# A change to a kernel

A Trainium2 kernel in raw Bass. Each change is traced through the code before it is run; then its result is given, and at the end why.

## The inputs

The reference program's inputs, by name, type and shape:

~~~text
L0_attn_x: float32 [1, 2048, 128]
L0_attn_q_w: float32 [128, 128]
L0_attn_k_w: float32 [128, 128]
L0_attn_v_w: float32 [128, 128]
L0_attn_o_w: float32 [128, 128]
L0_attn_o_b: float32 [128]
L0_attn_unity_scale: float32 []
L0_ffn_W_exp: float32 [128, 512]
L0_ffn_b_exp: float32 [512]
L0_ffn_up_weights: float32 [9, 256, 2, 2]
L0_ffn_up_bias: float32 [512]
L0_ffn_down_weights: float32 [9, 256, 2, 2]
L0_ffn_W_con: float32 [512, 128]
L0_ffn_b_con: float32 [128]
L0_ffn_down_bias: float32 [128]
~~~

## The kernel

This version passes the check below. Parts that the changes do not touch are left out, as marked.

~~~python
from contextlib import ExitStack
import numpy as np
import concourse.bass as bass
from concourse import mybir
F32 = mybir.dt.float32
I32 = mybir.dt.int32
BF16 = mybir.dt.bfloat16
ACT = mybir.ActivationFunctionType
ALU = mybir.AluOpType
AX = mybir.AxisListType
P = 128
S = 2048
NT = S // P
QB = 512
NB = S // QB
TB = QB // P
HID = 512
NC = HID // P
STAGES = 9
NH = 16
D = 8
G = 4
NG = NH // G
STRIDE = 4
LOCAL = 8
KEYS = S // STRIDE
NCH = KEYS // P
PARTS = 3
PROD = PARTS * PARTS * D
ROWS = PROD + PARTS
UPN = NC * (2 ** STAGES // NC * 2 - 2)
MIX = 2 * NC
NEAR = 2 * MIX + UPN
SLOT_LOADS = PARTS + 3
W = 64
WIN = 3 * (W + 2 * LOCAL) // 4
WSTEP = 3 * W // 4
PADK = 3 * LOCAL // 4
LK = 3 * S // 4 + 32
TK = 3 * P // 4
BW = (TB - 1) * TK + P
VC = 32
V1 = D + 1
VSW = 3 * V1
VLW = 2 * V1
XLW = 3 * S // 4 + 16
BIG = -1.0e30
EPS = 1e-5
SAFE = 40.0
SC = 2 * QB
NSTEP = 9
def program(nc, x, q_w, k_w, v_w, o_w, o_b, unity, w_exp_t, b_exp, up_near, up_far, up_b, dn_w, w_con, b_con, dn_b,
            ident, identb, mask_k, mask_q, head_sel, ones_s, ones_l, zeros_q, out):
    x_t = x[0].rearrange("(t p) f -> p t f", p=P)
    out_t = out[0].rearrange("(t p) f -> p t f", p=P)
    ctx = ExitStack()
    with ctx:
        def sb(name, shape, dt=F32):
            return ctx.enter_context(nc.sbuf_tensor(name, shape, dt))
        def sem(name):
            return ctx.enter_context(nc.semaphore(name))
        q_st = nc.dram_tensor("q_parts", [NB, PARTS, PARTS, P, QB], BF16, kind="Internal").ap()
        ks_st = nc.dram_tensor("k_strided_parts", [NCH, PARTS, P, P], BF16, kind="Internal").ap()
        kl_st = nc.dram_tensor("k_local_parts", [PARTS, P, LK], BF16, kind="Internal").ap()
        m_st = nc.dram_tensor("neg_max_by_query", [PARTS, NB, NH * TB, P], BF16, kind="Internal").ap()
        X = sb("resid", [P, NT, P])
        XN = sb("xnorm", [P, 2, TB, P])
        XT = sb("xnorm_t", [P, QB])
        GH = sb("gelu_h", [P, NC, QB])
        UPW = sb("up_folded", [P, HID])
        PRO = sb("prologue_or_parts", [P, 2 * NEAR + 2 * HID])
        WUP = PRO[:, 0:NEAR]
        WDN = PRO[:, NEAR:2 * NEAR]
        WUF = PRO[:, 2 * NEAR:2 * NEAR + HID]
        WT = PRO[:, 2 * NEAR + HID:2 * NEAR + 2 * HID].rearrange("p (c d) -> p c d", c=NC)
        DNW = sb("down_folded", [P, NC, P])
        WCON = sb("w_con_sb", [P, NC, P])
        ARENA = sb("probs_all", [P, 10 * SC])
        BEX = sb("b_exp_sb", [P, NC])
        UBC = sb("up_bias_sb", [P, NC])
        BUP = sb("bias_up", [P, NC])
        KUP = sb("up_mix", [P, NC, NC])
        KDN = sb("down_mix", [P, NC, NC])
        KU = sb("up_mixed", [P, NC, NC])
        XB = sb("minus_mean_rstd", [P, TB])
        ONE = sb("ones", [P, P])
        YB = sb("ffn_bias", [P, 2, P])
        OBB = sb("o_bias", [P, P])
        STAT = sb("stats", [P, NT, 6])
        MV = sb("mean_var", [P, NT, 2])
        VE = sb("var_eps", [P, NT])
        RS = sb("rstd", [P, NT])
        ID = sb("ident_sb", [P, P])
        IDB = sb("identb_sb", [P, P], BF16)
        MK = sb("mask_k_sb", [P, TB + 2, W])
        MQ = sb("mask_q_sb", [P, NT, WIN], BF16)
        QW = sb("q_w_sb", [P, P])
        KW = sb("k_w_sb", [P, P])
        VW = sb("v_w_sb", [P, P])
        OW = sb("o_w_sb", [P, P])
        UN = sb("unity_sb", [P, 1])
        SG = sb("sigm", [P, 4])
        QK = [ARENA[:, o:o + 2 * QB] for o in (12 * QB, 14 * QB)]
        QKR = ARENA[:, 16 * QB:18 * QB]
        LASTP = sb("last_parts", [P, 3 * QB])
        QKP = [t[:, o:o + 3 * QB].bitcast(BF16).rearrange("p (i s) -> p i s", i=PARTS) for t, o in ((PRO, 0), (PRO, 3 * QB), (PRO, 0), (LASTP, 0))]
        SOF, LOF = QB, QB + P
        VS = sb("v_strided", [P, NCH, NH * VSW + VC - VLW])
        VL = sb("v_local", [P, NT, NH * VLW + VC - VLW])
        ZB = sb("zerosb", [P, LK - PADK - 3 * S // 4], BF16)
        XN2 = sb("xnorm2", [P, TB, P])
        XT2 = sb("xnorm2_t", [P, QB])
        XTS = sb("xnorm2_t_strided", [P, NB, P])
        XTL = sb("xnorm2_t_local", [P, XLW])
        RSN = sb("rstd_tmp", [P, NT])
        SQ = sb("squares", [P, 2 * QB], BF16)
        HS = sb("head_sel_sb", [P, 32], BF16)
        NM = sb("norms", [64, NB])
        NX = sb("norms_max", [64, 1])
        FLT = sb("bound_row", [1, 64])
        FLP = sb("bound_products", [1, NH + 1])
        FLAG = sb("bounded", [1, 1], mybir.dt.int32)
        KS = sb("k_strided", [ROWS, NCH, NH, P], BF16)
        QS = sb("q_slots", [ROWS, NG, G, QB], BF16)
        KL = sb("k_local", [ROWS, NG, G, BW], BF16)
        PE_ = ARENA[:, 0:8 * SC].rearrange("p (a h c q) -> p a h c q", a=2, h=G, c=2)
        PL = ARENA[:, 8 * SC:9 * SC].rearrange("p (h t q) -> p h t q", h=G, t=TB)
        OS = sb("o_sb", [P, QB // 2])
        RD = sb("rden", [P, 2, G, 2])
        CT = sb("ctx_rows", [P, TB, P])
        CTT = sb("ctx_t", [P, QB])
        MXS = sb("max_strided", [P, NH, TB])
        MXL = sb("max_local", [P, NH, TB])
        MX = sb("neg_max", [P, NH, TB])
        MT = sb("neg_max_t", [NH * TB, P])
        MR = sb("neg_max_rest", [NH * TB, P])
        MP = sb("neg_max_parts", [NH * TB, PARTS, P], BF16)
        PS = ctx.enter_context(nc.psum_tensor("ps", [P, 8, 512], F32))
# ... lines 139 to 165 left out
        xb_ready = sem("xb_ready")
        table = sem("table")
        ln_step = sem("ln_step")
        xn_ready = sem("xn_ready")
        xt_ps = sem("xt_ps")
        xt_ready = sem("xt_ready")
        h_ps = sem("h_ps")
        g_ready = sem("g_ready")
        y_ps = sem("y_ps")
        y_done = sem("y_done")
        r_ready = sem("r_ready")
        x_out = sem("x_out")
        qx_ready = sem("qx_ready")
        qt_ps = sem("qt_ps")
        qt_ready = sem("qt_ready")
        qkv_ps = sem("qkv_ps")
        qk_ready = sem("qk_ready")
        v_ready = sem("v_ready")
        split = sem("split")
# ... lines 185 to 222 left out
        def levels(n, at):
            out, size = [], n
            while size <= NC * HID:
                out.append(ARENA[:, at:at + size])
                at += size
                size *= 2
            return out
        UPB = [WUP[:, 2 * MIX:2 * MIX + 2 * NC]] + levels(4 * NC, 0)
        WCM = ARENA[:, 2 * NC * HID:3 * NC * HID].rearrange("p (o j d) -> p o j d", o=NC, j=NC)
        DNB = [WDN[:, 2 * MIX:2 * MIX + 2 * NC]] + levels(4 * NC, 3 * NC * HID)[:STAGES - 3]
        def pairs_of(b):
            return range(max(0, TB * b - 1), TB * b + TB - (b < NB - 1))
        last_splits = [(NB - 2, 0), (NB - 1, 0), (NB - 2, 1), (NB - 2, 2), (NB - 1, 1), (NB - 1, 2)]
        def split_seen(b, part):
            return 4 * b + 4 if b < NB - 2 else 4 * (NB - 2) + 4 * last_splits.index((b, part)) + 4
        block = ctx.enter_context(nc.Block())
        @block.sync
        def _(sp):
            sp.dma_start(X[:, 0:TB, :], x_t[:, 0:TB, :]).then_inc(ld_x[0], 16)
            sp.dma_start(WDN[:, :], dn_w).then_inc(ld_dn, 16)
            sp.dma_start(WUP[:, :], up_near).then_inc(ld_up, 16)
            sp.dma_start(WCON[:, :, :], w_con.rearrange("(c p) d -> p c d", p=P)).then_inc(ld_wc, 16)
            sp.dma_start(X[:, TB:NT, :], x_t[:, TB:NT, :]).then_inc(ld_x[1], 16)
            sp.dma_start(QW[:, :], q_w).then_inc(ld_c, 16)
            sp.dma_start(KW[:, :], k_w).then_inc(ld_c, 16)
# ... lines 248 to 263 left out
            def write_strided(b):
                sp.wait_ge(split, split_seen(b, 0))
                sp.dma_start(ks_st[b].rearrange("j p k -> p j k"), QKP[b][:, :, SOF:LOF]).then_inc(ks_out[b], 16)
            def load_strided(b):
                sp.wait_ge(ks_out[b], 16)
                for i in range(PARTS):
                    sp.dma_start(KS[i * PARTS * D:(i + 1) * PARTS * D, b, :, :].rearrange("r h k -> r (h k)"),
                                 ks_st[b].rearrange("j (d h) k -> (j d) (h k)", h=NH)).then_inc(ld_ks[b], 16)
            def write_local(b):
                sp.wait_ge(split, split_seen(b, 1))
                sp.dma_start(kl_st[:, :, PADK + 3 * P * b:PADK + 3 * P * (b + 1)].rearrange("j p k -> p j k"),
                             QKP[b][:, :, LOF:2 * QB]).then_inc(kl_out[b], 16)
            def write_q(b):
                sp.wait_ge(split, split_seen(b, 2))
                for j in range(PARTS):
                    sp.dma_start(q_st[b, :, j].rearrange("i p s -> p i s"), QKP[b][:, :, 0:QB]).then_inc(q_out[b], 16)
            def load_q(it, g, done):
                src = q_st[it].rearrange("i j (d h) s -> (i j d) h s", h=NH)[:, G * g:G * (g + 1), :]
                sp.dma_start(QS[0:PROD, g, :, :], src).then_inc(done, 16)
            def load_k(it, g, done):
                keys = kl_st.rearrange("j (d h) s -> (j d) h s", h=NH)[:, G * g:G * (g + 1), it * 3 * P:it * 3 * P + BW]
                for i in range(PARTS):
                    sp.dma_start(KL[i * PARTS * D:(i + 1) * PARTS * D, g, :, :], keys).then_inc(done, 16)
            def load_max(it, g, done):
                sp.dma_start(QS[PROD:ROWS, g, :, :],
                             m_st[:, it, G * g * TB:(G * g + G) * TB, :].rearrange("i (h t) c -> i h (t c)", h=G)
                             ).then_inc(done, 16)
            def load_ones(it, g):
                hs = slice(G * g, G * g + G)
                sp.dma_start(KL[PROD:ROWS, g, :, :], ones_l[:, hs, it * 3 * P:it * 3 * P + BW]).then_inc(ld_q[g], 16)
            for g in range(NG):
# ... lines 295 to 345 left out
            for b in range(NB):
                sp.wait_ge(q_out[b], 16 * PARTS)
            for it in range(1, NB):
                for g in range(NG):
                    sp.wait_ge(o_ps, NG * (it - 1) + g + 1)
                    load_q(it, g, ld_q[g])
                    load_k(it, g, ld_q[g])
                    load_max(it, g, ld_q[g])
                    load_ones(it, g)
            for b in range(NB):
                sp.wait_ge(y_done, NB + b + 1)
                sp.dma_start(out_t[:, b * TB:(b + 1) * TB, :], X[:, b * TB:(b + 1) * TB, :]).then_inc(x_out, 16)
            sp.wait_ge(x_out, 16 * NB)
        @block.gpsimd
        def _(pool):
            pool.memset(ZB[:, :], 0.0).then_inc(zero_set, 1)
            pool.memset(XTL[:, 0:PADK], 0.0).then_inc(xtl_zero, 1)
            pool.memset(XTL[:, PADK + 3 * S // 4:XLW], 0.0).then_inc(xtl_zero, 1)
            pool.memset(VS[:, :, :], 0.0).then_inc(v_zero, 1)
            pool.memset(VL[:, :, :], 0.0).then_inc(v_zero, 1)
            pool.wait_ge(v_zero, 2)
            pool.memset(VS[:, :, 0:NH * VSW].rearrange("p c (h k) -> p c h k", h=NH)[:, :, :, V1 + D:V1 + D + 1], 1.0).then_inc(v_ones, 1)
            for r in range(2):
                pool.wait_ge(v_ones, r + 1)
                pool.memset(VL[r * W:(r + 1) * W, :, 0:NH * VLW].rearrange("p t (h k) -> p t h k", h=NH)[:, :, :, r * V1 + D:r * V1 + D + 1],
                            1.0).then_inc(v_ones, 1)
        @block.tensor
        def _(pe):
            def transpose_block(b):
                pe.wait_ge(xn_ready, b + 1)
                if b:
                    pe.wait_ge(xt_ready, b)
                for t in range(TB):
                    mm = pe.transpose(PS[:, 0, t * P:(t + 1) * P], XN[:, b % 2, t, :], ID[:, :])
                mm.then_inc(xt_ps, 1)
            def ffn_up(b, chunks=range(NC)):
                pe.wait_ge(xt_ready, b + 1)
                if 2 <= b < NB:
                    pe.wait_ge(qk_ready, 3 * (b - 1))
                for c in chunks:
                    if 2 <= b < NB and c == 2:
                        pe.wait_ge(v_ready, 3 * (b - 1))
                    if b % NB:
                        pe.wait_ge(g_ready, NC * (b - 1) + c + 1)
                    pe.matmul(PS[:, 1 + c, :], UPW[:, c * P:(c + 1) * P], XT[:, :], start=True, stop=True).then_inc(h_ps, 1)
# ... lines 391 to 416 left out
            ffn_up(0)
            def ffn_down(b):
                if b == 0:
                    pe.wait_ge(dnw_sb, 1)
                pe.wait_ge(g_ready, NC * (b + 1))
                if b % NB:
                    pe.wait_ge(y_done, b)
                for t in range(TB):
                    for c in range(NC):
                        mm = pe.matmul(PS[:, 5, t * P:(t + 1) * P], GH[:, c, t * P:(t + 1) * P], DNW[:, c, :],
                                       start=(c == 0), stop=(c == NC - 1))
                mm.then_inc(y_ps, 1)
            def turn_rows(b):
                pe.wait_ge(qx_ready, b + 1)
                if b:
                    pe.wait_ge(qt_ready, b)
                for t in range(TB):
                    natural = PS[:, 6, :].rearrange("p (a t r q) -> p a r t q", a=2, t=2, r=2)[:, t // 2, t % 2]
                    mm = pe.transpose(natural, XN2[:, t, :], ID[:, :])
                mm.then_inc(qt_ps, 1)
            def qkv(b):
                if b:
                    pe.wait_ge(qk_ready, 3 * b)
                    pe.wait_ge(v_ready, 3 * b)
                strided = PS[:, 2, 0:P] if b < NB - 1 else PS[:, 0, 0:P]
                pe.wait_ge(qtr_part, b + 1)
                pe.matmul(strided, KW[:, :], XTS[:, b, :], start=True, stop=True).then_inc(qkv_ps, 1)
# ... lines 444 to 455 left out
            def norm_sums(b):
                pe.wait_ge(sq_done, b + 1)
                if b:
                    pe.wait_ge(nm_step, b)
                for c in range(2):
                    mm = pe.matmul(PS[32 * c:32 * c + 32, 7, :], HS[:, :], SQ[:, QB * c:QB * (c + 1)], start=True, stop=True,
                                   skip_group_check=True)
                mm.then_inc(nm_ps, 1)
            def keep_clock(bank, n):
                for _ in range(n):
                    pe.matmul(PS[:, bank, :], UPW[:, 0:P], XT[:, :], start=True, stop=True)
            for b in range(NB + 1):
                if 0 < b < NB:
                    ffn_up(b)
                    if b < NB - 1:
                        transpose_block(b + 1)
                if b == NB:
                    skip_hint = pe.mark_branch_hint_location()
                    keep_clock(0, 2)
                if b:
                    turn_rows(b - 1)
                if b >= 2:
                    norm_sums(b - 2)
                if b < NB:
                    ffn_down(b)
                if b == 0:
                    transpose_block(1)
                if b:
                    qkv(b - 1)
            def first_score(k, h):
                pe.wait_ge(ld_ks[k // 2], 16 * PARTS)
                return pe.matmul(PS[:, 2 * k + h, :], KS[:, k // 2, 2 * (k % 2) + h, :], QS[:, 0, 2 * (k % 2) + h, :], start=True, stop=True)
            pe.wait_ge(ld_q[0], 16 * SLOT_LOADS)
            pe.wait_ge(qk_ready, 3 * NB)
# ... lines 490 to 501 left out
            with nc.body("pe_large_bound", valid_engines=[pe.engine]):
                for b in range(NB):
                    pe.wait_ge(ld_ks[b], 16 * PARTS)
                for it in range(NB):
                    pe.wait_ge(ld_mq, 16 * (PARTS + 1) * NG * (it + 1))
                    for t in range(TB):
                        for j in range(NG + 1):
                            n = 5 * TB * it + 5 * t + j
                            if n >= 2:
                                pe.wait_ge(mx_red, n - 1)
                            if n == 20 * it and it:
                                pe.wait_ge(mt_step, 5 * it)
                            half = 4 * (n % 2)
                            if j < NG:
                                for h in range(G):
                                    mm = pe.matmul(PS[:, half + h, :], QS[0:PROD, j, h, t * P:(t + 1) * P],
                                                   KS[0:PROD, :, G * j + h, :], start=True, stop=True)
                            else:
                                for c in range(2):
                                    pe.matmul(PS[:, half + c, 0:8 * WIN], IDB[:, :],
# ... lines 522 to 543 left out
            def scores(it, g, s):
                k = NSTEP * g + s
                if it or k >= 3:
                    pe.wait_ge(p_ready, NSTEP * NG * it + k - 2 if k >= 3 else NSTEP * NG * it)
                b0 = 2 * (k % 3)
                if s < 8:
# ... lines 550 to 576 left out
            def values_local(it, g):
                n = NG * it + g
                pe.wait_ge(pl_ready, n + 1)
                for t in range(TB):
                    for h in range(G):
                        at = VLW * (G * g + h)
                        mm = pe.matmul(PS[VC * h:VC * (h + 1), 6 + n % 2, t * W:(t + 1) * W], VL[:, TB * it + t, at:at + VC],
                                       PL[:, h, t, :], start=False, stop=True, skip_group_check=True)
                mm.then_inc(o_ps, 1)
            def turn(it, g):
                n = NG * it + g
                pe.wait_ge(o_sb, n + 1)
                for t in range(2):
                    mm = pe.transpose(PS[:, 6 + n % 2, QB // 2 + t * P:QB // 2 + (t + 1) * P], OS[:, t * P:(t + 1) * P], ID[:, :])
                mm.then_inc(ot_ps, 1)
            def ctx_turn(it):
                pe.wait_ge(o_ctx, 2 * NG * (it + 1))
                for t in range(TB):
                    mm = pe.transpose(PS[:, 7, t * P:(t + 1) * P], CT[:, t, :], ID[:, :])
                mm.then_inc(ct_ps, 1)
            def project(it):
                pe.wait_ge(ct_sb, it + 1)
                for t in range(TB):
                    mm = pe.matmul(PS[:, 7, t * P:(t + 1) * P], CTT[:, t * P:(t + 1) * P], OW[:, :], start=True, stop=True)
                mm.then_inc(op_ps, 1)
            for it in range(NB):
                for g in range(NG):
                    before = (it, g - 1) if g else (it - 1, NG - 1) if it else None
                    pe.wait_ge(ld_q[g], 16 * SLOT_LOADS * (it + 1))
                    for s in range(NSTEP):
# ... lines 607 to 618 left out
                        if s == 7 and it and g == 0:
                            ctx_turn(it - 1)
                        if s == 8 and it and g == 0:
                            project(it - 1)
            values(NB - 1, NG - 1, 3)
# ... lines 624 to 636 left out
        def _(act):
# ... lines 638 to 644 left out
            def operand(b):
                act.wait_ge(xt_ps, b + 1)
                if b:
                    act.wait_ge(h_ps, NC * b)
                act.activation(XT[:, :], PS[:, 0, :], ACT.Copy).then_inc(xt_ready, 1)
            def gelu(b):
                for c in range(NC):
                    act.wait_ge(h_ps, NC * b + c + 1)
                    if b and c == 0:
                        act.wait_ge(y_ps, b)
                    if b == 0 and c == 0:
                        act.wait_ge(bup_set, 1)
                    act.activation(GH[:, c, :], PS[:, 1 + c, :], ACT.Gelu, bias=BUP[:, c:c + 1]).then_inc(g_ready, 1)
            def squares(b):
                act.wait_ge(qk_ready, 3 * b + 3)
                if b:
                    act.wait_ge(nm_ps, b)
                act.activation(SQ[:, :], QK[b % 2], ACT.Square).then_inc(sq_done, 1)
            def qkv(b):
# ... lines 664 to 672 left out
                if b >= 2:
                    act.wait_ge(split, 4 * (b - 1))
                act.wait_ge(qkv_ps, 4 * b + (1 if b == NB - 1 else 2))
                act.activation(sk, PS[:, 2, 0:P] if b < NB - 1 else PS[:, 0, 0:P], ACT.Copy).then_inc(qk_ready, 1)
                act.wait_ge(qkv_ps, 4 * b + 2)
                act.activation(lk, PS[:, 2, P:QB], ACT.Copy).then_inc(qk_ready, 1)
                act.wait_ge(qkv_ps, 4 * b + 3)
                if b == 0:
                    act.wait_ge(sig, 3)
                act.activation(q, PS[:, 1, :], ACT.Copy, scale=SG[:, 2:3]).then_inc(qk_ready, 1)
                if b == NB - 1:
                    squares(b)
                act.wait_ge(qkv_ps, 4 * b + 4)
                vps = PS[:, 3:5, :].rearrange("p a b -> p (a b)")
                n = len(pairs_of(b))
                act.activation(VS[:, b, 0:NH * VSW].rearrange("p (h k) -> p h k", h=NH)[:, :, V1:V1 + D],
                               vps[:, 0:P].rearrange("p (h d) -> p h d", d=D), ACT.Copy).then_inc(v_ready, 1)
                for r in range(2):
                    rows, ts = slice(r * W, (r + 1) * W), slice(pairs_of(b)[0], pairs_of(b)[0] + n)
                    act.activation(VL[rows, ts, 0:NH * VLW].rearrange("p t (h k) -> p t h k", h=NH)[:, :, :, r * V1:r * V1 + D],
                                   vps[rows, P:(n + 1) * P].rearrange("p (t h d) -> p t h d", t=n, d=D), ACT.Copy).then_inc(v_ready, 1)
            act.wait_ge(xb_ready, 1)
            for t in range(TB):
                ins = act.activation(XN[:, 0, t, :], X[:, t, :], ACT.Identity, bias=XB[:, t:t + 1], scale=RS[:, t:t + 1])
            ins.then_inc(xn_ready, 1)
            act.wait_ge(dn_mix, 1)
            act.wait_ge(ld_wc, 16)
            for j in range(NC):
                for o in range(NC):
                    ins = act.activation(WCM[:, o, j, :], WCON[:, o, :], ACT.Copy, scale=KDN[:, o, j:j + 1])
                ins.then_inc(wc_mix, 1)
            act.wait_ge(ld_un, 16)
            act.activation(SG[:, 0:1], UN[:, :], ACT.Exp, scale=-1.0).then_inc(sig, 1)
            act.wait_ge(sig, 1)
            act.activation(SG[:, 3:4], SG[:, 0:1], ACT.Gelu).then_inc(table, 1)
            act.wait_ge(dnw_ps, 1)
            act.activation(DNW[:, :, :].rearrange("p c d -> p (c d)"), PS[:, 2, :], ACT.Copy).then_inc(dnw_sb, 1)
            operand(0)
            act.wait_ge(upw_ps, 1)
# ... lines 712 to 725 left out
            for it in range(NB):
                for g in range(NG):
                    u = NG * it + g
                    for s in range(NSTEP):
# ... lines 730 to 732 left out
                        if s < 8:
                            ch, m = s // 2, s % 2
                            if u and m == 0:
                                act.wait_ge(pv_done, 4 * (u - 1) + ch + 1)
                            if u == 0 and s == 5:
                                act.wait_ge(split, split_seen(NB - 1, 2))
                                act.wait_ge(sq_done, NB)
                            act.activation(PE_[:, ch // 2, 2 * m:2 * m + 2, ch % 2, :], PS[:, b0:b0 + 2, :], ACT.Exp).then_inc(p_ready, 1)
                        else:
                            if u:
                                act.wait_ge(o_ps, u)
# ... lines 744 to 752 left out
        @block.vector
        def _(dve):
            lnc = [0]
            def ln_link(ins):
                lnc[0] += 1
                ins.then_inc(ln_step, 1)
            def ln_next(ins):
                ln_link(ins)
                dve.wait_ge(ln_step, lnc[0])
            def moments(a, n):
                for t in range(a, a + n):
                    ln_link(dve.bn_stats(STAT[:, t, :], X[:, t, :]))
                dve.wait_ge(ln_step, lnc[0])
                for t in range(a, a + n):
                    ln_link(dve.bn_aggr(MV[:, t, :], STAT[:, t, :]))
                dve.wait_ge(ln_step, lnc[0])
            def rstd(a, n):
                v, y, z = VE[:, a:a + n], RS[:, a:a + n], RSN[:, a:a + n]
                ln_next(dve.tensor_scalar(v, MV[:, a:a + n, 1], EPS, None, ALU.add))
                ln_next(dve.tensor_scalar(y.bitcast(I32), v.bitcast(I32), -0.5, float(0x5F3759DF), ALU.mult, ALU.add))
                for _ in range(3):
                    ln_next(dve.scalar_tensor_tensor(z, y, -0.5, y, ALU.mult, ALU.mult))
                    ln_next(dve.tensor_tensor(z, z, v, ALU.mult))
                    ln_next(dve.scalar_tensor_tensor(y, z, 1.5, y, ALU.add, ALU.mult))
            def layernorm(a, n):
                moments(a, n)
                rstd(a, n)
            def normalize(b, xn, done):
                if done is xn_ready:
                    xn = xn[:, b % 2]
                for t in range(TB):
                    i = (b % NB) * TB + t
                    ins = dve.tensor_scalar(xn[:, t, :], X[:, i, :], MV[:, i, 0:1], RS[:, i:i + 1], ALU.subtract, ALU.mult)
                ins.then_inc(done, 1)
            def add_bias(b):
                ts = slice((b % NB) * TB, (b % NB) * TB + TB)
                dve.wait_ge(xn_ready, b + 1)
                bias = YB[:, 0:1, :].to_broadcast([P, TB, P])
                dve.scalar_tensor_tensor(X[:, ts, :], bias, 0.5, X[:, ts, :], ALU.mult, ALU.add).then_inc(r_ready, 1)
            dve.memset(ONE[:, :], 1.0).then_inc(one_set, 1)
            def widen(new, old, w, m, done):
                v = new.rearrange("p (m h s) -> p m h s", m=m, h=2)
                o = old.rearrange("p (m s) -> p m s", m=m)[:, :, None, :].to_broadcast(list(v.shape))
                dve.tensor_tensor(v, o, w, ALU.mult).then_inc(done, 1)
            def mix(out, w, done):
                dve.tensor_tensor(out[:, :, :].rearrange("p o j -> p (o j)").rearrange("p (h m k) -> p h m k", h=2, k=2),
                                  w[:, 0:MIX].rearrange("p (h m) -> p h m", h=2)[:, :, :, None].to_broadcast([P, 2, NC, 2]),
                                  w[:, MIX:2 * MIX].rearrange("p (m k) -> p m k", k=2)[:, None, :, :].to_broadcast([P, 2, NC, 2]),
                                  ALU.mult).then_inc(done, 1)
            dve.wait_ge(ld_x[0], 16)
            layernorm(0, TB)
            dve.scalar_tensor_tensor(XB[:, :], MV[:, 0:TB, 0], -1.0, RS[:, 0:TB], ALU.mult, ALU.mult).then_inc(xb_ready, 1)
            dve.wait_ge(ld_dn, 16)
            mix(KDN, WDN, dn_mix)
            at = 2 * MIX + 2 * NC
            for st in range(1, STAGES - 2):
                n = NC * 2 ** (st + 1)
                o = DNB[st - 1][:, :, None].to_broadcast([P, n // 2, 2])
                w = WDN[:, at:at + n].rearrange("p (m h) -> p m h", h=2)
                dve.tensor_tensor(DNB[st].rearrange("p (m h) -> p m h", h=2), o, w, ALU.mult).then_inc(dn_fold, 1)
                dve.wait_ge(dn_fold, st)
                at += n
# ... lines 815 to 830 left out
            dve.wait_ge(bup_ps, 1)
            dve.tensor_tensor(KU[:, :, :], KUP[:, :, :], PS[:, 3, 0:NC][:, None, :].to_broadcast([P, NC, NC]), ALU.mult).then_inc(bup_step, 1)
            dve.wait_ge(bup_step, 1)
            dve.tensor_reduce(BUP[:, :], KU[:, :, :], AX.X, ALU.add).then_inc(bup_step, 1)
            dve.wait_ge(bup_step, 2)
            dve.wait_ge(ld_bx, 16 * 2)
            dve.tensor_tensor(BUP[:, :], BUP[:, :], UBC[:, :], ALU.add).then_inc(bup_set, 1)
            dve.wait_ge(ld_x[1], 16)
            layernorm(TB, NT - TB)
            dve.wait_ge(xn_ready, 1)
            normalize(1, XN, xn_ready)
            dve.wait_ge(sig, 1)
            dve.tensor_scalar(SG[:, 1:2], SG[:, 0:1], float(np.sqrt(D)), float(np.sqrt(D)), ALU.mult, ALU.add).then_inc(sig, 1)
            dve.wait_ge(sig, 2)
            dve.reciprocal(SG[:, 2:3], SG[:, 1:2]).then_inc(sig, 1)
            dve.wait_ge(ld_c, 16 * 11)
            dve.tensor_tensor(YB[:, 0, :], YB[:, 0, :], YB[:, 1, :], ALU.add).then_inc(r_ready, 1)
            dve.wait_ge(r_ready, 1)
            def ffn_ahead(b):
                dve.wait_ge(xt_ps, b)
                normalize(b + 1, XN, xn_ready)
            def ffn_sum(b):
                add_bias(b)
                dve.wait_ge(r_ready, b + 2)
                dve.wait_ge(y_ps, b + 1)
                ts = slice((b % NB) * TB, (b % NB) * TB + TB)
                dve.scalar_tensor_tensor(X[:, ts, :], PS[:, 5, :].rearrange("p (t d) -> p t d", t=TB), 0.5, X[:, ts, :],
                                         ALU.mult, ALU.add).then_inc(y_done, 1)
            def split_cols(b, cols, seen):
                x, p, rest = QK[b % 2][:, cols], QKP[b][:, :, cols], QKR[:, cols]
                dve.tensor_copy(p[:, 0, :], x).then_inc(split, 1)
                dve.wait_ge(split, seen + 1)
                dve.tensor_tensor(rest, x, p[:, 0, :], ALU.subtract).then_inc(split, 1)
                dve.wait_ge(split, seen + 2)
                dve.tensor_copy(p[:, 1, :], rest).then_inc(split, 1)
                dve.wait_ge(split, seen + 3)
                dve.tensor_tensor(p[:, 2, :], rest, p[:, 1, :], ALU.subtract).then_inc(split, 1)
            def split_block(b):
                dve.wait_ge(qk_ready, 3 * b + 3)
                split_cols(b, slice(0, 2 * QB), 4 * b)
            def split_part(b, part):
                if (b, part) == last_splits[0]:
                    dve.wait_ge(ks_out[0], 16)
                    dve.wait_ge(q_out[0], 16 * PARTS)
                    dve.wait_ge(kl_out[0], 16)
                dve.wait_ge(qk_ready, 3 * b + 1 + part)
                split_cols(b, (slice(SOF, LOF), slice(LOF, 2 * QB), slice(0, SOF))[part], split_seen(b, part) - 4)
            def norms(b):
                dve.wait_ge(nm_ps, b + 1)
                dve.tensor_reduce(NM[:, b:b + 1], PS[0:64, 7, :], AX.X, ALU.max).then_inc(nm_step, 1)
            for b in range(NB):
                ffn_sum(b)
                dve.wait_ge(y_done, b + 1)
                layernorm(b * TB, TB)
                if b:
                    dve.wait_ge(qt_ps, b)
                normalize(b, XN2, qx_ready)
                if b < NB - 2:
                    ffn_ahead(b + 1)
                if b == NB - 1:
                    split_part(NB - 2, 0)
                if b >= 2:
                    norms(b - 2)
                if b and b < NB - 1:
                    split_block(b - 1)
            norms(NB - 2)
# ... lines 897 to 902 left out
            dve.wait_ge(nm_step, NB + 2)
            dve.tensor_tensor(FLP[:, 0:NH], PS[0:1, 7, 0:NH], FLT[:, 0:NH], ALU.mult).then_inc(nm_step, 1)
            dve.wait_ge(nm_step, NB + 3)
            dve.tensor_reduce(FLP[:, NH:NH + 1], FLP[:, 0:NH], AX.X, ALU.max).then_inc(nm_step, 1)
# ... lines 907 to 911 left out
            with dve.If(dve.value_load(FLAG[0:1, 0:1], min_val=0, max_val=1) == 0):
                for it in range(NB):
                    for t in range(TB):
                        for j in range(NG + 1):
# ... lines 916 to 918 left out
                            if j < NG:
                                dve.tensor_reduce(MXS[:, G * j:G * j + G, t], PS[:, half:half + 4, :], AX.X, ALU.max).then_inc(mx_red, 1)
                            else:
                                dve.tensor_reduce(MXL[:, :, t].rearrange("p (c h) -> p c h", c=2),
                                                  PS[:, half:half + 2, 0:8 * WIN].rearrange("p c (h k) -> p c h k", h=8),
# ... lines 924 to 926 left out
                    dve.wait_ge(mx_step, 2 * it + 1)
                    dve.tensor_scalar(MX[:, :, :], MX[:, :, :], -1.0, None, ALU.mult).then_inc(mx_step, 1)
                    dve.wait_ge(mt_ps, it + 1)
                    dve.tensor_copy(MT[:, :], PS[0:NH * TB, 0, 0:P]).then_inc(mt_step, 1)
                    dve.wait_ge(mt_step, 5 * it + 1)
                    if it:
                        dve.wait_ge(mx_out, 16 * it)
                    dve.tensor_copy(MP[:, 0, :], MT[:, :]).then_inc(mt_step, 1)
                    dve.wait_ge(mt_step, 5 * it + 2)
                    dve.tensor_tensor(MR[:, :], MT[:, :], MP[:, 0, :], ALU.subtract).then_inc(mt_step, 1)
                    dve.wait_ge(mt_step, 5 * it + 3)
                    dve.tensor_copy(MP[:, 1, :], MR[:, :]).then_inc(mt_step, 1)
                    dve.wait_ge(mt_step, 5 * it + 4)
                    dve.tensor_tensor(MP[:, 2, :], MR[:, :], MP[:, 1, :], ALU.subtract).then_inc(mt_step, 1)
            dve.end_ifs()
            dve.wait_ge(qx_ready, NB)
            def finish_unit(it, g):
                n = NG * it + g
                dve.wait_ge(o_ps, n + 1)
                if n:
                    dve.wait_ge(ot_ps, n)
                dve.tensor_copy(OS[:, :], PS[:, 6 + n % 2, 0:QB // 2]).then_inc(o_sb, 1)
                dve.wait_ge(ot_ps, n + 1)
                ov = PS[:, 6 + n % 2, QB // 2:QB].rearrange("p (t h c) -> p t h c", t=2, h=G)
                dve.reciprocal(RD[:, :, :, :], ov[:, :, :, D:D + V1 + 1:V1]).then_inc(o_den, 1)
                dve.wait_ge(o_den, n + 1)
                if g == 0 and it:
                    dve.wait_ge(ct_ps, it)
                for r in range(2):
                    dve.tensor_tensor(CT[:, r:TB:2, G * D * g:G * D * (g + 1)].rearrange("p t (h d) -> p t h d", h=G),
                                      ov[:, :, :, r * V1:r * V1 + D], RD[:, :, :, r:r + 1].to_broadcast([P, 2, G, D]),
                                      ALU.mult).then_inc(o_ctx, 1)
            def finish_block(it):
                ts = slice(it * TB, it * TB + TB)
                dve.tensor_tensor(X[:, ts, :], X[:, ts, :], OBB[:, None, :].to_broadcast([P, TB, P]), ALU.add).then_inc(obias_added, 1)
                dve.wait_ge(ct_ps, it + 1)
                dve.tensor_copy(CTT[:, :], PS[:, 7, :]).then_inc(ct_sb, 1)
                dve.wait_ge(obias_added, it + 1)
                dve.wait_ge(op_ps, it + 1)
                dve.tensor_tensor(X[:, ts, :], PS[:, 7, :].rearrange("p (t d) -> p t d", t=TB), X[:, ts, :],
                                  ALU.add).then_inc(x2_done, 1)
            def mask_local(it, g):
                n = NG * it + g
                dve.wait_ge(p_ready, NSTEP * n + 9)
                edge = 0 if it == 0 else 2 if it == NB - 1 else 1
                band = MK[:, edge:edge + TB, :].rearrange("p t q -> p (t q)")[:, None, :].to_broadcast([P, G, TB * W])
                pl = PL[:, :, :, :].rearrange("p h t q -> p h (t q)")
                dve.scalar_tensor_tensor(pl, pl, 3.0e38, band, ALU.min, ALU.mult).then_inc(pl_ready, 1)
            for it in range(NB):
                for g in range(NG):
# ... lines 977 to 981 left out
                    mask_local(it, g)
                    if it and g == 0:
                        dve.wait_ge(x2_done, it)
                        moments((it - 1) * TB, TB)
                    if it and g == 1:
                        rstd((it - 1) * TB, TB)
                    if it == 1 and g == 2:
                        normalize(NB, XN, xn_ready)
                    if it == 2 and g == 2:
                        ffn_ahead(NB)
            finish_unit(NB - 1, NG - 1)
            finish_block(NB - 1)
            dve.wait_ge(x2_done, NB)
            layernorm((NB - 1) * TB, TB)
            ffn_sum(NB)
            for b in range(NB + 1, 2 * NB):
# ... lines 998 to 1000 left out
def constants():
# ... lines 1002 to 1008 left out
    for t in range(TB + 2):
        for w in range(2):
            key = (0 if t == 0 else NT - 1 if t == TB + 1 else 1) * P + w * W + np.concatenate([rel, np.zeros(W - WIN)])
            mask_k[w, :, t, :] = inside & ((key >= 0) & (key < S))[:, None]
    mq = np.zeros((P, NT, WIN), np.float32)
    for t in range(NT):
        for w in range(2):
            key = t * P + w * W + rel
# ... lines 1017 to 1021 left out
    return {
        "ident": np.eye(P, dtype=np.float32), "identb": np.eye(P).astype(bf),
        "mask_k": mask_k.reshape(P, TB + 2, W), "mask_q": mq.astype(bf), "head_sel": np.tile(np.eye(NH, 32), (D, 1)).astype(bf),
# ... lines 1025 to 1027 left out
def mix_layout(w):
    p, h = np.arange(P), np.arange(2)
    far = w[STAGES - 1][h[None, :, None] * P + p[:, None, None]]
    near = w[STAGES - 2][h[None, :, None] * P + p[:, None, None]]
    far, near = far[:, :, 0], near[:, :, 0]
    return np.concatenate([far.transpose(0, 2, 1, 3).reshape(P, -1), near.transpose(0, 2, 1, 3).reshape(P, -1)], 1)
def up_layout(w):
    w = w.reshape(STAGES, HID // 2, 2, 2)
    p, c, h = (np.arange(n).reshape(sh) for n, sh in ((P, (P, 1, 1, 1)), (NC, (1, NC, 1, 1)), (2, (1, 1, 2, 1))))
    near = [mix_layout(w)]
    for st in range(STAGES - 2):
        s = np.arange(2 ** st)
        pair = (c * 2 ** (6 - st) + (p >> (st + 1))) * 2 ** st + s
        near.append(w[st][pair, h, (p >> st) & 1].reshape(P, -1))
    c, s = np.arange(NC)[:, None, None], np.arange(P)
    seven = w[STAGES - 2][(c >> 1) * P + s, h[0], c & 1]
    eight = w[STAGES - 1].transpose(2, 1, 0)
    return np.concatenate(near, 1), np.concatenate([seven.reshape(2, HID), eight.reshape(2, HID)])
def down_layout(w):
    w = w.reshape(STAGES, HID // 2, 2, 2)
    p, h = np.arange(P)[:, None, None], np.arange(2)
    near = [mix_layout(w)]
    for st in range(STAGES - 3, -1, -1):
        hi = np.arange(NC * 2 ** (6 - st))[:, None]
        near.append(w[st][hi * 2 ** st + (p & (2 ** st - 1)), (p >> st) & 1, h].reshape(P, -1))
    return np.concatenate(near, 1)
_INS = ["L0_attn_x", "L0_attn_q_w", "L0_attn_k_w", "L0_attn_v_w", "L0_attn_o_w", "L0_attn_o_b", "L0_attn_unity_scale",
        "L0_ffn_W_exp", "L0_ffn_b_exp", "L0_ffn_up_weights", "L0_ffn_up_far", "L0_ffn_up_bias", "L0_ffn_down_weights", "L0_ffn_W_con",
        "L0_ffn_b_con", "L0_ffn_down_bias"]
def kernel(**inputs):
# ... lines 1058 to 1074 left out
    for name, a in arrays.items():
        args.append(nc.dram_tensor(name, a.shape, mybir.dt.from_np(a.dtype), kind="ExternalInput").ap())
    args.append(nc.dram_tensor("out", (1, S, P), F32, kind="ExternalOutput").ap())
# ... lines 1078 to 1081 left out
~~~

## The check

Each version is built for the chip and then run in the instruction-level simulator with its race detector on. The run must end, and the outputs must be finite and agree with the reference within bounds. A version can fail by a data race, a semaphore race, a deadlock, NaN or inf, wrong values, a read of memory that it has not written, or a refusal by the build. The simulator fills memory that was never written with NaN and refuses most reads of bytes that still belong to an earlier tile.

## Change 1, to the kernel above

~~~diff
--- before.py
+++ after.py
@@ -1,4 +1,5 @@
 from contextlib import ExitStack
+import math
 import numpy as np
 import concourse.bass as bass
 from concourse import mybir
@@ -47,6 +48,7 @@
 BIG = -1.0e30
 EPS = 1e-5
 SAFE = 40.0
+CUBE = math.sqrt(0.375)
 SC = 2 * QB
 NSTEP = 9
 def program(nc, x, q_w, k_w, v_w, o_w, o_b, unity, w_exp_t, b_exp, up_near, up_far, up_b, dn_w, w_con, b_con, dn_b,
@@ -172,6 +174,8 @@
         h_ps = sem("h_ps")
         g_ready = sem("g_ready")
         y_ps = sem("y_ps")
+        y_half = sem("y_half")
+        y_first = sem("y_first")
         y_done = sem("y_done")
         r_ready = sem("r_ready")
         x_out = sem("x_out")
@@ -235,6 +239,8 @@
         last_splits = [(NB - 2, 0), (NB - 1, 0), (NB - 2, 1), (NB - 2, 2), (NB - 1, 1), (NB - 1, 2)]
         def split_seen(b, part):
             return 4 * b + 4 if b < NB - 2 else 4 * (NB - 2) + 4 * last_splits.index((b, part)) + 4
+        def down_bank(b, t):
+            return PS[:, 4, :] if b % NB == NB - 1 and t >= 2 else PS[:, 5, :]
         block = ctx.enter_context(nc.Block())
         @block.sync
         def _(sp):
@@ -352,10 +358,14 @@
                     load_k(it, g, ld_q[g])
                     load_max(it, g, ld_q[g])
                     load_ones(it, g)
-            for b in range(NB):
+            for b in range(NB - 1):
                 sp.wait_ge(y_done, NB + b + 1)
                 sp.dma_start(out_t[:, b * TB:(b + 1) * TB, :], X[:, b * TB:(b + 1) * TB, :]).then_inc(x_out, 16)
-            sp.wait_ge(x_out, 16 * NB)
+            sp.wait_ge(y_first, 2)
+            sp.dma_start(out_t[:, NT - TB:NT - 2, :], X[:, NT - TB:NT - 2, :]).then_inc(x_out, 16)
+            sp.wait_ge(y_done, 2 * NB)
+            sp.dma_start(out_t[:, NT - 2:NT, :], X[:, NT - 2:NT, :]).then_inc(x_out, 16)
+            sp.wait_ge(x_out, 16 * (NB + 1))
         @block.gpsimd
         def _(pool):
             pool.memset(ZB[:, :], 0.0).then_inc(zero_set, 1)
@@ -372,10 +382,10 @@
         @block.tensor
         def _(pe):
             def transpose_block(b):
-                pe.wait_ge(xn_ready, b + 1)
                 if b:
                     pe.wait_ge(xt_ready, b)
                 for t in range(TB):
+                    pe.wait_ge(xn_ready, TB * b + t + 1)
                     mm = pe.transpose(PS[:, 0, t * P:(t + 1) * P], XN[:, b % 2, t, :], ID[:, :])
                 mm.then_inc(xt_ps, 1)
             def ffn_up(b, chunks=range(NC)):
@@ -423,14 +433,16 @@
                     pe.wait_ge(y_done, b)
                 for t in range(TB):
                     for c in range(NC):
-                        mm = pe.matmul(PS[:, 5, t * P:(t + 1) * P], GH[:, c, t * P:(t + 1) * P], DNW[:, c, :],
+                        mm = pe.matmul(down_bank(b, t)[:, t * P:(t + 1) * P], GH[:, c, t * P:(t + 1) * P], DNW[:, c, :],
                                        start=(c == 0), stop=(c == NC - 1))
+                    if t == 1 and b % NB == NB - 1:
+                        mm.then_inc(y_half, 1)
                 mm.then_inc(y_ps, 1)
             def turn_rows(b):
-                pe.wait_ge(qx_ready, b + 1)
                 if b:
                     pe.wait_ge(qt_ready, b)
                 for t in range(TB):
+                    pe.wait_ge(qx_ready, TB * b + t + 1)
                     natural = PS[:, 6, :].rearrange("p (a t r q) -> p a r t q", a=2, t=2, r=2)[:, t // 2, t % 2]
                     mm = pe.transpose(natural, XN2[:, t, :], ID[:, :])
                 mm.then_inc(qt_ps, 1)
@@ -693,8 +705,7 @@
                                    vps[rows, P:(n + 1) * P].rearrange("p (t h d) -> p t h d", t=n, d=D), ACT.Copy).then_inc(v_ready, 1)
             act.wait_ge(xb_ready, 1)
             for t in range(TB):
-                ins = act.activation(XN[:, 0, t, :], X[:, t, :], ACT.Identity, bias=XB[:, t:t + 1], scale=RS[:, t:t + 1])
-            ins.then_inc(xn_ready, 1)
+                act.activation(XN[:, 0, t, :], X[:, t, :], ACT.Identity, bias=XB[:, t:t + 1], scale=RS[:, t:t + 1]).then_inc(xn_ready, 1)
             act.wait_ge(dn_mix, 1)
             act.wait_ge(ld_wc, 16)
             for j in range(NC):
@@ -759,21 +770,28 @@
             def ln_next(ins):
                 ln_link(ins)
                 dve.wait_ge(ln_step, lnc[0])
-            def moments(a, n):
+            def statistics(a, n):
                 for t in range(a, a + n):
                     ln_link(dve.bn_stats(STAT[:, t, :], X[:, t, :]))
+            def aggregate(a, n):
                 dve.wait_ge(ln_step, lnc[0])
                 for t in range(a, a + n):
                     ln_link(dve.bn_aggr(MV[:, t, :], STAT[:, t, :]))
                 dve.wait_ge(ln_step, lnc[0])
+            def moments(a, n):
+                statistics(a, n)
+                aggregate(a, n)
             def rstd(a, n):
                 v, y, z = VE[:, a:a + n], RS[:, a:a + n], RSN[:, a:a + n]
                 ln_next(dve.tensor_scalar(v, MV[:, a:a + n, 1], EPS, None, ALU.add))
-                ln_next(dve.tensor_scalar(y.bitcast(I32), v.bitcast(I32), -0.5, float(0x5F3759DF), ALU.mult, ALU.add))
-                for _ in range(3):
-                    ln_next(dve.scalar_tensor_tensor(z, y, -0.5, y, ALU.mult, ALU.mult))
-                    ln_next(dve.tensor_tensor(z, z, v, ALU.mult))
-                    ln_next(dve.scalar_tensor_tensor(y, z, 1.5, y, ALU.add, ALU.mult))
+                ln_next(dve.tensor_scalar(y.bitcast(I32), v.bitcast(I32), -0.5, float(0x5F1FFFF9), ALU.mult, ALU.add))
+                ln_next(dve.scalar_tensor_tensor(z, y, -0.703952253, y, ALU.mult, ALU.mult))
+                ln_next(dve.tensor_tensor(z, z, v, ALU.mult))
+                ln_next(dve.scalar_tensor_tensor(y, z, 0.703952253 * 2.38924456, y, ALU.add, ALU.mult))
+                ln_next(dve.scalar_tensor_tensor(z, y, CUBE, y, ALU.mult, ALU.mult))
+                ln_next(dve.tensor_tensor(z, z, v, ALU.mult))
+                ln_next(dve.scalar_tensor_tensor(z, z, -1.25 / CUBE, z, ALU.add, ALU.mult))
+                ln_next(dve.scalar_tensor_tensor(y, z, 1.875, y, ALU.add, ALU.mult))
             def layernorm(a, n):
                 moments(a, n)
                 rstd(a, n)
@@ -782,11 +800,10 @@
                     xn = xn[:, b % 2]
                 for t in range(TB):
                     i = (b % NB) * TB + t
-                    ins = dve.tensor_scalar(xn[:, t, :], X[:, i, :], MV[:, i, 0:1], RS[:, i:i + 1], ALU.subtract, ALU.mult)
-                ins.then_inc(done, 1)
+                    dve.tensor_scalar(xn[:, t, :], X[:, i, :], MV[:, i, 0:1], RS[:, i:i + 1], ALU.subtract, ALU.mult).then_inc(done, 1)
             def add_bias(b):
                 ts = slice((b % NB) * TB, (b % NB) * TB + TB)
-                dve.wait_ge(xn_ready, b + 1)
+                dve.wait_ge(xn_ready, TB * (b + 1))
                 bias = YB[:, 0:1, :].to_broadcast([P, TB, P])
                 dve.scalar_tensor_tensor(X[:, ts, :], bias, 0.5, X[:, ts, :], ALU.mult, ALU.add).then_inc(r_ready, 1)
             dve.memset(ONE[:, :], 1.0).then_inc(one_set, 1)
@@ -837,7 +854,7 @@
             dve.tensor_tensor(BUP[:, :], BUP[:, :], UBC[:, :], ALU.add).then_inc(bup_set, 1)
             dve.wait_ge(ld_x[1], 16)
             layernorm(TB, NT - TB)
-            dve.wait_ge(xn_ready, 1)
+            dve.wait_ge(xn_ready, TB)
             normalize(1, XN, xn_ready)
             dve.wait_ge(sig, 1)
             dve.tensor_scalar(SG[:, 1:2], SG[:, 0:1], float(np.sqrt(D)), float(np.sqrt(D)), ALU.mult, ALU.add).then_inc(sig, 1)
@@ -849,13 +866,22 @@
             def ffn_ahead(b):
                 dve.wait_ge(xt_ps, b)
                 normalize(b + 1, XN, xn_ready)
+            def sum_tiles(b, a, e, done):
+                ts = slice((b % NB) * TB + a, (b % NB) * TB + e)
+                dve.scalar_tensor_tensor(X[:, ts, :], down_bank(b, a)[:, a * P:e * P].rearrange("p (t d) -> p t d", t=e - a), 0.5, X[:, ts, :],
+                                         ALU.mult, ALU.add).then_inc(done, 1)
             def ffn_sum(b):
                 add_bias(b)
                 dve.wait_ge(r_ready, b + 2)
+                last = b % NB == NB - 1
+                if last:
+                    dve.wait_ge(y_half, b // NB + 1)
+                    sum_tiles(b, 0, 2, y_first)
+                    if b < NB:
+                        dve.wait_ge(y_first, 1)
+                        statistics(b * TB, 2)
                 dve.wait_ge(y_ps, b + 1)
-                ts = slice((b % NB) * TB, (b % NB) * TB + TB)
-                dve.scalar_tensor_tensor(X[:, ts, :], PS[:, 5, :].rearrange("p (t d) -> p t d", t=TB), 0.5, X[:, ts, :],
-                                         ALU.mult, ALU.add).then_inc(y_done, 1)
+                sum_tiles(b, 2 if last else 0, TB, y_done)
             def split_cols(b, cols, seen):
                 x, p, rest = QK[b % 2][:, cols], QKP[b][:, :, cols], QKR[:, cols]
                 dve.tensor_copy(p[:, 0, :], x).then_inc(split, 1)
@@ -881,7 +907,12 @@
             for b in range(NB):
                 ffn_sum(b)
                 dve.wait_ge(y_done, b + 1)
-                layernorm(b * TB, TB)
+                if b < NB - 1:
+                    layernorm(b * TB, TB)
+                else:
+                    statistics(b * TB + 2, 2)
+                    aggregate(b * TB, TB)
+                    rstd(b * TB, TB)
                 if b:
                     dve.wait_ge(qt_ps, b)
                 normalize(b, XN2, qx_ready)
@@ -939,7 +970,7 @@
                     dve.wait_ge(mt_step, 5 * it + 4)
                     dve.tensor_tensor(MP[:, 2, :], MR[:, :], MP[:, 1, :], ALU.subtract).then_inc(mt_step, 1)
             dve.end_ifs()
-            dve.wait_ge(qx_ready, NB)
+            dve.wait_ge(qx_ready, TB * NB)
             def finish_unit(it, g):
                 n = NG * it + g
                 dve.wait_ge(o_ps, n + 1)
~~~

### Trace

1. The diff, hunk by hunk.
   - `import math`, `CUBE`: a scalar constant.
   - New semaphores `y_half`, `y_first`.
   - `down_bank(b, t)`: bank 4 for b = 3 or 7 with t >= 2, otherwise bank 5.
   - sync: the last output block leaves as two DMAs, and the final `x_out` count is 16 * 5.
   - tensor: `transpose_block` and `turn_rows` wait per tile on `xn_ready` and `qx_ready`; `ffn_down` writes `down_bank` and increments `y_half`.
   - scalar: block 0 of `XN` increments `xn_ready` four times.
   - vector: `moments` is split, `rstd` gets new steps, `normalize` increments per tile, three thresholds are multiplied by TB, `sum_tiles` is new, and block 3's layernorm is split.

2. Do the new `xn_ready` counts hold? The scalar engine supplies 1 to 4. The vector engine waits `dve.wait_ge(xn_ready, TB)` before `normalize(1, ...)`, so its 5 to 8 come after. Block 2 gives 9 to 12, block 3 gives 13 to 16, and `normalize(NB, ...)` gives 17 to 20. `transpose_block(2)`, tile 0, waits for 9 and tile 3 for 12. `add_bias(3)` waits for 16. Each increment sits on the instruction that produces the tile, and that vector wait puts the scalar engine's increments first, so no two sources can meet one threshold in different orders.

3. `XN` reuse: `ffn_ahead(1)` waits `xt_ps` 1 and then writes slot 0, whose four block-0 transposes have completed. `ffn_ahead(2)` waits 2 and writes slot 1. The bank 0 reuse wait, `xt_ready` b, still precedes the first transpose. These orders survive.

4. `qx_ready`: blocks give 1-4, 5-8, 9-12, 13-16. `turn_rows(2)` waits 9 to 12. The later vector wait is `TB * NB` = 16, matching the total. `XN2` is rewritten only after `qt_ps` b. Any unseen wait on these two semaphores cannot be judged.

5. `rstd` arithmetic: the first step forms y(1.68192 - 0.70395 v y²), as the constants 0.703952253 and 2.38924456 intend. With e = v y², the next steps form CUBE·e, then (CUBE·e - 1.25/CUBE)·CUBE·e = 0.375e² - 1.25e, and then y(1.875 - 1.25e + 0.375e²). That is the third-order inverse square root step. Its error is cubic in the first step's error, so roughly 1e-3 becomes about 1e-9. Every dependent operation goes through `ln_next`. Values are sound.

6. Split statistics at b = 3. Tiles 12 and 13 are summed with `y_first`, then `dve.wait_ge(y_first, 1)` precedes `statistics(12, 2)`. Tiles 14 and 15 are summed with `y_done`, then `dve.wait_ge(y_done, 4)` precedes `statistics(14, 2)`. `aggregate` waits for the whole `lnc[0]`. At b = 7 the full `layernorm` is not needed; only the sums and DMAs follow. The sync engine waits `y_first` 2 for tiles 12 and 13 and `y_done` 8 for 14 and 15. The `x_out` total is 3 + 2 = 5 DMAs, which matches 16 * (NB + 1).

7. `y_half`: the increment is on the last matmul of t = 1 and `y_ps` on the last matmul of t = 3, two different instructions. `b // NB + 1` is 1 at b = 3 and 2 at b = 7. While the vector engine reads bank 5, the tensor engine writes only bank 4 for t = 2, 3. This is the purpose of the second bank, and the pair is clean.

8. Who else uses bank 4 around `ffn_down(3)`? Before it, `ffn_up(3)` with c = 3 writes `PS[:, 4]`; its reader is gelu, and `pe.wait_ge(g_ready, NC * (b + 1))` = 16 covers that. The block-1 value copy in banks 3 and 4 is covered by `v_ready` 6 at c == 2. Entry into bank 4 is ordered.

9. Leaving bank 4: after `ffn_down(3)`, the same trip of the tensor loop calls `qkv(b - 1)` = `qkv(2)`. Its value result is `vps = PS[:, 3:5, :]`. `pairs_of(2)` is range(7, 11), n = 4, so the scalar engine reads `vps[rows, P:(n + 1) * P]`, columns 128 to 639. Columns 512 to 639 are bank 4, columns 0 to 127, so `qkv(2)` must write bank 4 there. The down result lies in bank 4, columns 256 to 511: disjoint bytes, same bank, same four quadrants.

10. Does anything make `qkv(2)`'s write follow the vector read `sum_tiles(3, 2, 4, y_done)`? Among the printed waits on its path:
    - `qk_ready` 6 and `v_ready` 6: scalar copies of block 1.
    - `qtr_part` 3: the copy of `turn_rows(2)`, which needs `qx_ready` 12, made by the vector engine in trip 2, before `ffn_sum(3)`. The printed vector loop contains no such copy.
    - `norm_sums(1)`: `nm_step` 1, from `norms(0)` in vector trip 2.
    - The scalar `qkv(2)` waits `split` 4, from `split_block(0)` in trip 1.

    None of these is after `ffn_sum(3)`. `ffn_down(3)` itself waits `y_done` 3 only. Part of `qkv` (the value matmuls) is left out, so a wait there is unseen, but the former bank 5 use gave no reason for one.

11. How wide is the window? The vector engine waits `y_half`, sums two tiles, waits `y_first`, runs two `bn_stats`, and only then takes `y_ps` 4 and reads bank 4. The tensor engine is free to go on into `qkv(2)` meanwhile. The scalar value copies of block 2 then read bank 4 as well, also unordered with the vector read. The Trainium skill's PSUM page says that two different engines on one bank and quadrant collide even at disjoint columns, reads against reads included, and that the guard must be by bank. This is an unordered pair of exactly that kind.

12. `qkv(3)` for comparison: n = 5, columns to 767, bank 4 columns 0 to 255. `turn_rows(3)` waits `qx_ready` 13 to 16, which come after `y_done` 4, so that block is ordered. The columns were kept apart for data, but block 2 lacks the bank order.

13. Second feed-forward: for b = 7 the last gelu read is covered by `g_ready` 32, and no later write to bank 4 is printed. Scores after the first phase lie behind `turn_rows(3)`. Neither adds a fault, nor does any printed wait lack its increment, so no hang is visible.

14. Weighing: counts, values and buffers hold. The one open access is the vector read of bank 4 at b = 3 against the tensor write and scalar reads of `qkv(2)`. No printed wait orders them, so the forecast is a data race reported as a PSUM bank conflict. The remaining doubt is an unseen wait in `qkv`, or a detector that sees only real overlap in time.

Verdict before the run: it fails with a data race (chance of passing: 30 in 100).

### Result

The version failed with a data race.

~~~text
PsumBankConflict: PSUM bank conflict (core 0): PE WRITE(ps) and the earlier DVE READ(ps) both use PSUM bank 4, partitions 0-31, and nothing orders them: the earlier instruction is DVE instruction #172 and engine PE is only synchronized with DVE instructions through #163.
Prior Instruction I-4527 : DVE TensorScalarPtr wait:S[y_ps]>=4 out=[dt.float32@resid_set+1792:[[2048, 128], [1, 256]]] in=[dt.float32@ps_set+2304:[[4096, 128], [1, 256]], 0.5, dt.float32@resid_set+1792:[[2048, 128], [1, 256]]] op0=AluOpType.mult reverse0=False op1=AluOpType.add reverse1=False apply_transpose=False is_tensor_scalar_addr=False is_scalar_tensor_tensor=True is_tensor_tensor_scan=False negate_second_output=False  update:S[y_done]++1
Current Instruction I-663 :  PE Matmult out=[dt.float32@ps_set+2048:[[4096, 64], [1, 128]]] in=[dt.float32@v_w_sb_set:[[128, 128], [1, 128]], dt.float32@xnorm2_t_local_set+960:[[1552, 128], [1, 64]]] start_tensor_calc=True stop_tensor_calc=True tile_size=(128, 64) tile_position=(0, 0) 
  Fi
~~~

## Trying a fix

Step 10 found it. DVE's offset 2304 is bank 4, column 256: `sum_tiles(3, 2, 4, y_done)`. PE's offset 2048 is column 0; XTL offset 960 is ten steps of `TK`, pair 10, hence `qkv(2)`. A repair must order that write after `y_done` 4. The message is cut.

~~~diff
--- before.py
+++ after.py
@@ -454,4 +454,6 @@
                 pe.wait_ge(qtr_part, b + 1)
                 pe.matmul(strided, KW[:, :], XTS[:, b, :], start=True, stop=True).then_inc(qkv_ps, 1)
+                if b == NB - 2:
+                    pe.wait_ge(y_done, NB)
                 pe.wait_ge(qtr_ready, b + 1)
                 pe.matmul(PS[:, 2, P:QB], KW[:, :], XTL[:, PADK + 3 * P * b:PADK + 3 * P * (b + 1)], start=True, stop=True).then_inc(qkv_ps, 1)
~~~

The tensor engine now waits for the bank 4 read before the value matmuls of `qkv(2)`, and the scalar copies follow those through `qkv_ps`. No deadlock appears: `ffn_sum(3)` needs `ffn_down(3)`, already issued, and vector trip 2 needs only `qkv(1)` and earlier work. The half sums and bank 4 stay. The remaining risk is a second fault in left-out lines, such as an unscaled `xn_ready` wait or another use of bank 4. Chance of passing: 87 in 100.

The patched version passed the check.

The run confirms that the added wait orders the pair; the patched version was not run on a chip. The patch cures the fault but adds more order than needed: the local-key product of `qkv(2)`, printed after the wait, is held too, and so is the query product, whose line is left out but which the scalar engine's `qkv_ps` counts place third. That overlap is given up. "A repair must order that write" is too strong: moving the vector read out of bank 4 would also do.

## Why change 1 failed

The deciding rule, that columns apart do not help within one bank and quadrant, is stated by the Trainium skill's PSUM page and enforced by the check.

The kernel before the change kept the whole down result in bank 5, outside `PS[:, 3:5, :]`, so the value products needed no wait for its reader.

The fault can also occur on a chip (not run there): by that page, overlapping accesses raise an error and can return wrong data.

The trace in hindsight. Steps 9 and 10 decided it, and both hold. One figure is off: in step 5 the product of 0.703952253 and 2.38924456 is 1.68191, not 1.68192, which changes nothing in the verdict.

Step 9 inferred the tensor write from the scalar read, since the value matmuls are left out; the message confirms it. The doubt in steps 10 and 14 about an unseen wait in `qkv` is settled: none orders the pair.

Step 11's second pair, the scalar value copy of block 2 against the same vector read, was not reached by the failing run. In the patched version the copy follows the value matmuls through `qkv_ps`, and so follows the read as well.

To carry over. When a change moves a matmul result to another PSUM bank, list every other user of that bank until the new reader finishes, and require an order, by one wait or a chain of waits, between any two accesses by different engines to the same bank and quadrant, even where the columns are disjoint.
